# A change to a kernel

A Trainium2 kernel in raw Bass. Each change is traced through the code before it is run; then its result is given, and at the end why.

## The inputs

From the reference program:

~~~python
kernel_name = 'mk_sandwich_d1_jaxref_r4_2f2326'
~~~

The reference program's inputs, by name, type and shape:

~~~text
L0_attn_x: float32 [16, 512, 256]
L0_attn_Wk: float32 [256, 256]
L0_attn_Wv: float32 [256, 256]
L0_attn_Wr: float32 [256, 256]
L0_attn_Wo: float32 [256, 256]
L0_attn_spatial_decay: float32 [256]
L0_attn_spatial_first: float32 [256]
L0_attn_mix_k: float32 [256]
L0_attn_mix_v: float32 [256]
L0_attn_mix_r: float32 [256]
L0_ffn_gate_w: float32 [8, 256]
L0_ffn_gate_b: float32 [8]
L0_ffn_w1: float32 [8, 256, 256]
L0_ffn_b1: float32 [8, 256]
L0_ffn_w3: float32 [8, 256, 256]
L0_ffn_b3: float32 [8, 256]
L0_ffn_w2: float32 [8, 256, 256]
L0_ffn_b2: float32 [8, 256]
L0_ffn_ws1: float32 [512, 256]
L0_ffn_bs1: float32 [512]
L0_ffn_ws3: float32 [512, 256]
L0_ffn_bs3: float32 [512]
L0_ffn_ws2: float32 [256, 512]
L0_ffn_bs2: float32 [256]
~~~

## The kernel

This version passes the check below. Parts that the changes do not touch are left out, as marked.

~~~python
from contextlib import ExitStack
import concourse.bass as bass
from concourse import mybir
F32 = mybir.dt.float32
F32R = mybir.dt.float32r
ALU = mybir.AluOpType
ACT = mybir.ActivationFunctionType
P = 128
EPS = 1e-5
NOBODY = 1e9
def inside(s, n):
    return not isinstance(s, int) or 0 <= s < n
def wait(eng, sem, count):
    if not isinstance(count, int) or count > 0:
        eng.wait_ge(sem, count)
def hold(pool, scratch, held, step, *waits):
    for sem, count in waits:
        wait(pool, sem, count)
    wait(pool, held, step)
    pool.tensor_tensor(scratch[:, 0:1], scratch[:, 1:2], scratch[:, 1:2], ALU.add).then_inc(held, 1)
SCALES = 4
HALF, PER_ROW, EPSILON, MINUS_HALF = range(4)
def scale_constants(pool, consts, row, ready):
    for k, v in ((HALF, 0.5), (PER_ROW, 1.0 / row), (EPSILON, EPS), (MINUS_HALF, -0.5)):
        pool.memset(consts[:, k, :], v).then_inc(ready, 1)
    pool.wait_ge(ready, 4)
def layernorm_scales(pool, consts, stats, sums, half_diff, var, mean, rstd, ordered, s, ready, negative=False):
    pool.tensor_tensor(sums[:, :, :], stats[:, :, 1:3], stats[:, :, 4:6], ALU.add)
    pool.tensor_tensor(half_diff[:, :], stats[:, :, 1], stats[:, :, 4], ALU.subtract).then_inc(ordered, 1)
    pool.wait_ge(ordered, s * SCALES + 1)
    pool.tensor_tensor(mean[:, :], sums[:, :, 0], consts[:, MINUS_HALF if negative else HALF, :], ALU.mult)
# ... lines 32 to 40 left out
def landed(s, parity, dmas=1):
    return (s - parity + 2) * (8 * dmas)
def steps(eng, body, first, loop_first, loop_end, end):
    for i in range(first, loop_first):
        body(i, i % 2)
    with eng.Fori(loop_first // 2, loop_end // 2) as pair:
        body(pair * 2, 0)
        body(pair * 2 + 1, 1)
    for i in range(loop_end, end):
        body(i, i % 2)
def split_weights(nc, attn_w, mix, ffn_w, gate_w, w_hi, w_lo, wo_hi, wo_lo, w13, w2, gw):
    K, V, R = range(3)
    HERE, SHIFT, REST = range(3)
    CC, C = attn_w.shape[2:]
    W13 = w13["hi"].shape[1] * w13["hi"].shape[2] * w13["hi"].shape[3]
    with ExitStack() as ctx:
        def sb(name, shape, dt=F32):
            return ctx.enter_context(nc.sbuf_tensor(f"w_{name}", shape, dt))
        def sem(name):
            return ctx.enter_context(nc.semaphore(f"w_{name}"))
# ... lines 61 to 75 left out
        def words(ap):
            return ap.bitcast(F32)
        def flat(w):
            return w.rearrange("p a b n -> p (a b n)") if len(w.shape) == 4 else w.rearrange("p a n -> p (a n)")
        @block.sync
        def _(sp):
            sp.dma_start(mix_c[:, :, :], mix).then_inc(mix_in, 16)
            sp.dma_start(w_raw[:, :, :, :], attn_w).then_inc(w_in, 16)
            sp.dma_start(ffn_raw[:, :], ffn_w).then_inc(ffn_in, 16)
            sp.dma_start(gw_raw[:, :, :], gate_w).then_inc(ffn_in, 16)
        @block.scalar
        def _(act):
            act.wait_ge(ffn_in, 32)
            act.activation(flat(w13["hi"][:, :, :, :]), ffn_raw[:, 0:W13], ACT.Copy).then_inc(ffn_hi_ready, 1)
            act.activation(flat(w2["hi"][:, :, :]), ffn_raw[:, W13:], ACT.Copy).then_inc(ffn_hi_ready, 1)
            act.activation(gw["hi"][:, :, :], gw_raw[:, :, :], ACT.Copy).then_inc(ffn_hi_ready, 1)
            act.wait_ge(mixed_ready, 1)
            act.activation(w_hi[:, :, :, :], w_mixed[:, :, :, :], ACT.Copy).then_inc(hi_ready, 1)
            act.activation(wo_hi[:, :, :], w_raw[:, 3, :, :], ACT.Copy).then_inc(hi_ready, 1)
        @block.gpsimd
        def _(pool):
            pool.wait_ge(ffn_hi_ready, 3)
            pool.tensor_tensor(flat(w2["lo"][:, :, :]), ffn_raw[:, W13:], words(flat(w2["hi"][:, :, :])), ALU.subtract)
            pool.tensor_tensor(gw["lo"][:, :, :], gw_raw[:, :, :], words(gw["hi"][:, :, :]), ALU.subtract)
        @block.vector
        def _(dve):
# ... lines 102 to 113 left out
            dve.tensor_tensor(flat(w13["lo"][:, :, :, :]), ffn_raw[:, 0:W13], words(flat(w13["hi"][:, :, :, :])),
                              ALU.subtract)
            dve.wait_ge(hi_ready, 2)
            dve.tensor_tensor(w_lo[:, :, :, :], w_mixed[:, :, :, :], words(w_hi[:, :, :, :]), ALU.subtract)
            dve.tensor_tensor(wo_lo[:, :, :], w_raw[:, 3, :, :], words(wo_hi[:, :, :]), ALU.subtract)
def first_pass(nc, x, attn_w, mix, decay, first, ident, tri, ones, ffn_w, shared_biases, gate_w, gate_b, rank_start,
               earlier, region_start, numbers, logits, rank, count, x1_dram, shared_y, slots_x):
    SEQS, T, C = x.shape
    SUBS = T // P
    ROW = slots_x.shape[1]
    CC = C // P
    SHIFTED = C // 4
    Q = shared_biases.shape[2]
    E = gate_w.shape[2]
    assert CC == 2 and SUBS == 4 and 2 * SHIFTED == P and T == 512 and SEQS % 2 == 0 and Q == 4
    K, V, R = range(3)
    HERE, SHIFT, REST = range(3)
    with ExitStack() as ctx:
        def sb(name, shape, dt=F32):
            return ctx.enter_context(nc.sbuf_tensor(f"f_{name}", shape, dt))
        def psum(name, shape):
            return ctx.enter_context(nc.psum_tensor(f"f_{name}", shape, F32))
        def sem(name):
            return ctx.enter_context(nc.semaphore(f"f_{name}"))
# ... lines 138 to 145 left out
        eye = sb("eye", [P, P])
        bias = sb("bias", [P, 2, Q])
        decay_c = sb("decay_c", [P, CC])
        first_c = sb("first_c", [P, CC])
# ... lines 150 to 155 left out
        z_hi = sb("z_hi", [P, CC, T], F32R)
        z_lo = sb("z_lo", [P, CC, T], F32R)
        zs_hi = sb("zs_hi", [P, T], F32R)
        zs_lo = sb("zs_lo", [P, T], F32R)
        ek = [sb(f"ek{c}", [P, T]) for c in range(CC)]
        eku = [sb(f"eku{c}", [P, T]) for c in range(CC)]
        er = [sb(f"er{c}", [P, T]) for c in range(CC)]
        ekv = [sb(f"ekv{c}", [P, T]) for c in range(CC)]
        a_sum = [sb(f"a_sum{c}", [P, T + 1]) for c in range(CC)]
        b_sum = [sb(f"b_sum{c}", [P, T + 1]) for c in range(CC)]
        num = [sb(f"num{c}", [P, T]) for c in range(CC)]
        den = [sb(f"den{c}", [P, T]) for c in range(CC)]
        g = [sb(f"g{c}", [P, T]) for c in range(CC)]
        g_hi = sb("g_hi", [P, CC, T], F32R)
        g_lo = sb("g_lo", [P, CC, T], F32R)
        on = sb("on", [P, SUBS, C])
        x1 = [sb(f"x1{p}", [P, SUBS, C]) for p in range(2)]
        xf = [sb(f"xf{p}", [P, SUBS, ROW]) for p in range(2)]
        f_hi = [sb(f"f_hi{p}", [P, CC, T], F32R) for p in range(2)]
        f_lo = [sb(f"f_lo{p}", [P, CC, T], F32R) for p in range(2)]
        act_h = [sb(f"act_h{p}", [P, T]) for p in range(2)]
        h = [sb(f"h{p}", [P, T]) for p in range(2)]
        h_hi = sb("h_hi", [P, Q, T], F32R)
        h_lo = sb("h_lo", [P, Q, T], F32R)
        y = [sb(f"y{half}", [P, SUBS // 2, C]) for half in range(2)]
        tri_in = sb("tri_in", [P, P])
        ones_in = sb("ones_in", [P, P])
        tri_s = sb("tri", [P, P], F32R)
        ones_s = sb("ones", [P, P], F32R)
        gate_bias = sb("gate_bias", [P, E])
        start_s = sb("rank_start", [P, E])
        earlier_s = sb("earlier", [P, 1, E, E])
        number_s = sb("numbers", [P, SEQS * SUBS])
        lg = sb("lg", [P, SUBS, E])
        as_high = sb("as_high", [P, SUBS, E, E])
        before_it = sb("before_it", [P, SUBS, E])
        after_it = sb("after_it", [P, SUBS, E])
        rank_now = sb("rank_now", [P, SUBS, E])
        mask = sb("mask", [P, SUBS, E], F32R)
        pos = sb("pos", [P, SUBS, E])
        picked = [sb(f"picked{k}", [P, SUBS, E]) for k in range(2)]
        slot = [sb(f"slot{k}", [P, SUBS]) for k in range(2)]
        at = [[sb(f"at{p}{k}", [P, SUBS], mybir.dt.uint32) for k in range(2)] for p in range(2)]
# ... lines 199 to 211 left out
        h1_ps = psum("h1_ps", [P, T])
        h3_ps = psum("h3_ps", [P, T])
        turn_ps = psum("turn_ps", [P, CC, T])
        o_ps = turn_ps[:, :, :].rearrange("p a (b n) -> p (a b) n", n=C)
# ... lines 216 to 257 left out
        h_ready = sem("h_ready")
        hhi_ready = sem("hhi_ready")
        hlo_ready = sem("hlo_ready")
        y_done = sem("y_done")
        y_read = sem("y_read")
# ... lines 263 to 275 left out
        CONSTS = 11
        RANK_STEPS, PLACE_STEPS = 6, 3
        block = ctx.enter_context(nc.Block())
        LOOP = (4, SEQS - 2)
        END = SEQS + 3
        def by_tiles(rows):
            return rows.rearrange("(j p) c -> p j c", p=P)
        @block.sync
        def _(sp):
            sp.dma_start(eye[:, :], ident).then_inc(consts_in, 16)
            sp.dma_start(decay_c[:, :], decay).then_inc(consts_in, 16)
            sp.dma_start(first_c[:, :], first).then_inc(consts_in, 16)
            sp.dma_start(bias[:, :, :], shared_biases).then_inc(consts_in, 16)
            sp.dma_start(tri_in[:, :], tri).then_inc(consts_in, 16)
            sp.dma_start(ones_in[:, :], ones).then_inc(consts_in, 16)
# ... lines 291 to 328 left out
        def _(pe):
            pe.wait_ge(consts_in, 16 * CONSTS)
            def turn(s):
                if not inside(s, SEQS):
                    return
                pe.wait_ge(xn_ready, s + 1)
                wait(pe, on_ready, min(s - 1, SEQS) if isinstance(s, int) else s - 1)
                for c in range(CC):
                    for j in range(SUBS):
                        last = pe.transpose(turn_ps[:, c, j * P:(j + 1) * P], xn[:, j, c * P:(c + 1) * P], eye[:, :])
                last.then_inc(turned, 1)
# ... lines 340 to 370 left out
            def turn_xf(s, p, c):
                if not inside(s, SEQS):
                    return
                if c == 0:
                    pe.wait_ge(xf_ready, s + 1)
                    wait(pe, counts_read, s)
                    wait(pe, y_read, 2 * s - 2)
                else:
                    pe.wait_ge(flo_ready, 2 * s + 1)
                for j in range(SUBS):
                    last = pe.transpose(shared_ps[:, j * P:(j + 1) * P], xf[p][:, j, c * P:(c + 1) * P], eye[:, :])
                last.then_inc(f_turned, 1)
            def route(s, p):
                if not inside(s, SEQS):
                    return
                pe.wait_ge(flo_ready, 2 * s + 2)
                for j in range(SUBS):
                    n = 0
                    for c in range(CC):
                        for a, w in ((f_hi, gw["hi"]), (f_lo, gw["hi"]), (f_hi, gw["lo"])):
                            last = pe.matmul(logits_ps[:, j, :], a[p][:, c, j * P:(j + 1) * P], w[:, c, :],
                                             start=(n == 0), stop=(n == 5))
                            n += 1
                last.then_inc(logits_done, 1)
            def count_tokens(s):
                if not inside(s, SEQS):
                    return
                pe.wait_ge(mask_ready, s + 1)
                for j in range(SUBS):
                    for n in range(j):
                        pe.matmul(rank_ps[:, j, :], ones_s[:, :], mask[:, n, :], start=(n == 0), stop=False)
                    pe.matmul(rank_ps[:, j, :], tri_s[:, :], mask[:, j, :], start=(j == 0), stop=True)
                for n in range(SUBS):
                    last = pe.matmul(total_ps, ones_s[:, :], mask[:, n, :], start=(n == 0), stop=(n == SUBS - 1))
                last.then_inc(counted, 1)
            def inner(s, p, q):
                if not inside(s, SEQS):
                    return
                if q == 0:
                    pe.wait_ge(flo_ready, 2 * s + 2)
                for which, out, read in ((0, h1_ps, silu_ready), (1, h3_ps, h_ready)):
                    wait(pe, read, s * Q + q)
                    n = 0
# ... lines 414 to 419 left out
            def outer(s, half):
                if not inside(s, SEQS):
                    return
                if half == 0:
                    pe.wait_ge(hlo_ready, (s + 1) * Q)
                    pe.wait_ge(counts_read, min(s + 2, SEQS) if isinstance(s, int) else s + 2)
                else:
                    pe.wait_ge(y_read, 2 * s + 1)
                for j in range(SUBS // 2):
                    n = 0
                    at = (half * (SUBS // 2) + j) * P
                    for q in range(Q):
                        for a, b in ((h_hi, w2["hi"]), (h_lo, w2["hi"]), (h_hi, w2["lo"])):
                            last = pe.matmul(y_ps[:, j, :], a[:, q, at:at + P], b[:, q, :],
                                             start=(n == 0), stop=(n == 3 * Q - 1))
# ... lines 435 to 453 left out
        def _(act):
# ... lines 455 to 458 left out
            def exps(s, c):
                if not inside(s, SEQS):
                    return
                act.wait_ge(kvr_done, 2 * s + c + 1)
                wait(act, den_ready, 2 * s + c - 1)
                act.activation(ek[c][:, :], k_ps[:, :], ACT.Exp).then_inc(exps_ready, 1)
                act.activation(eku[c][:, :], k_ps[:, :], ACT.Exp, bias=u[:, c:c + 1]).then_inc(exps_ready, 1)
                act.activation(er[c][:, :], r_ps[:, :], ACT.Exp, scale=-1.0).then_inc(exps_ready, 1)
            def prepare(i, which, function):
                wait(act, warmed, 2 * (i + 1) + which)
                act.activation(warm[:, 1:2], warm[:, 0:1], function).then_inc(warmed, 1)
            def high(s):
                if not inside(s, SEQS):
                    return
                act.wait_ge(turned, s + 1)
                wait(act, kvr_done, 2 * s)
                if not isinstance(s, int) or s > 0:
                    act.wait_ge(zs_ready, 64 * s)
                act.activation(z_hi[:, :, :], turn_ps[:, :, :], ACT.Copy).then_inc(zhi_ready, 1)
            def g_high(s, c):
                if not inside(s, SEQS):
                    return
                act.wait_ge(g_ready, 2 * s + c + 1)
                wait(act, o_done, s)
                act.activation(g_hi[:, c, :], g[c][:, :], ACT.Copy).then_inc(ghi_ready, 1)
            def normalise_x1(s, p):
                if not inside(s, SEQS):
                    return
                act.wait_ge(offset_ready, s + 1)
                wait(act, sent[p], landed(s - 2, p, 2 * SUBS))
                wait(act, f_turned, 2 * s - 2)
                for j in range(SUBS):
                    last = act.activation(xf[p][:, j, 0:C], x1[p][:, j, :], ACT.Identity, bias=offset[p][:, j:j + 1],
                                          scale=rstd[LN_X1][p][:, j:j + 1])
                last.then_inc(xf_ready, 1)
            def f_high(s, p, c):
                if not inside(s, SEQS):
                    return
                act.wait_ge(f_turned, 2 * s + c + 1)
                wait(act, inner_done, (s - 1) * Q)
                wait(act, logits_done, s - 1)
                act.activation(f_hi[p][:, c, :], shared_ps[:, :], ACT.Copy).then_inc(fhi_ready, 1)
            def silu(s, q):
                if not inside(s, SEQS):
                    return
                act.wait_ge(inner_done, s * Q + q + 1)
                wait(act, h_ready, s * Q + q - 1)
                act.activation(act_h[q % 2][:, :], h1_ps[:, :], ACT.Silu, bias=bias[:, 0, q:q + 1])\
                    .then_inc(silu_ready, 1)
            def h_high(s, q):
                if not inside(s, SEQS):
                    return
                act.wait_ge(h_ready, s * Q + q + 1)
                wait(act, y_done, 2 * s)
                act.activation(h_hi[:, q, :], h[q % 2][:, :], ACT.Copy).then_inc(hhi_ready, 1)
            def read_y(s, half):
                if not inside(s, SEQS):
                    return
                act.wait_ge(y_done, 2 * s + half + 1)
                if not isinstance(s, int) or s > 0:
                    act.wait_ge(y_stored[half], 16 * s)
                act.activation(y[half][:, :, :], y_ps, ACT.Copy).then_inc(y_read, 1)
            def body(i, par):
                h_high(i - 3, 3)
                exps(i, 0)
                f_high(i - 2, par, 1)
                exps(i, 1)
                prepare(i, 0, ACT.Silu)
                silu(i - 2, 0)
                g_high(i, 0)
                read_y(i - 3, 0)
                silu(i - 2, 1)
                read_y(i - 3, 1)
                h_high(i - 2, 0)
                h_high(i - 2, 1)
                silu(i - 2, 2)
# ... lines 535 to 543 left out
        def _(dve):
# ... lines 545 to 557 left out
            def moments(k, s, p, src):
                for j in range(SUBS):
                    last = dve.bn_stats(stats[k][p][:, j, :], src[:, j, :])
                last.then_inc(stats_ready[k], 1)
            def normalise(k, s, p, out, src):
                dve.wait_ge(rstd_ready[k], s + 1)
                for j in range(SUBS):
                    last = dve.tensor_scalar(out[:, j, :], src[:, j, :], mean[k][p][:, j:j + 1],
                                             rstd[k][p][:, j:j + 1], ALU.subtract, ALU.mult)
                return last
            def moments_x(s, p):
                if inside(s, SEQS):
                    dve.wait_ge(x_loaded[p], landed(s, p))
                    moments(LN_X, s, p, x_in[p])
            def normalise_x(s, p):
                if inside(s, SEQS):
                    wait(dve, turned, s)
                    normalise(LN_X, s, p, xn, x_in[p]).then_inc(xn_ready, 1)
            def low(s):
                if inside(s, SEQS):
                    dve.wait_ge(zhi_ready, s + 1)
                    dve.tensor_tensor(z_lo[:, :, :], turn_ps[:, :, :], z_hi[:, :, :].bitcast(F32),
                                      ALU.subtract).then_inc(zlo_ready, 1)
            def scans(s, c):
                if not inside(s, SEQS):
                    return
                dve.wait_ge(exps_ready, 6 * s + 3 * c + 2)
                dve.tensor_tensor(ekv[c][:, :], ek[c][:, :], v_ps[:, :], ALU.mult).then_inc(ekv_ready, 1)
                dve.tensor_tensor(num[c][:, :], eku[c][:, :], v_ps[:, :], ALU.mult).then_inc(v_used, 1)
                wait(dve, bd_ready, 2 * s + c - 1)
                dve.tensor_tensor_scan(b_sum[c][:, 1:T + 1], ew[:, c:c + 1].to_broadcast([P, T]), ek[c][:, :],
                                       0.0, ALU.mult, ALU.add)
                dve.wait_ge(ekv_ready, 2 * s + c + 1)
                dve.tensor_tensor_scan(a_sum[c][:, 1:T + 1], ew[:, c:c + 1].to_broadcast([P, T]), ekv[c][:, :],
                                       0.0, ALU.mult, ALU.add).then_inc(scans_ready, 1)
            def denominator(s, c):
                if not inside(s, SEQS):
                    return
                dve.wait_ge(exps_ready, 6 * s + 3 * c + 3)
                dve.wait_ge(bd_ready, 2 * s + c + 1)
                dve.scalar_tensor_tensor(out=den[c][:, :], in0=er[c][:, :], scalar=1.0, in1=den[c][:, :],
                                         op0=ALU.add, op1=ALU.mult).then_inc(den_ready, 1)
            def invert(s, c, at):
                if not inside(s, SEQS):
                    return
                dve.wait_ge(den_ready, 2 * s + c + 1)
                dve.reciprocal(den[c][:, at], den[c][:, at]).then_inc(rec_ready, 1)
            def gate(s, c, n):
                if not inside(s, SEQS):
                    return
                dve.wait_ge(rec_ready, 3 * s + n)
                wait(dve, glo_ready, 2 * s + c - 1)
                dve.tensor_tensor(g[c][:, :], num[c][:, :], den[c][:, :], ALU.mult).then_inc(g_ready, 1)
            def moments_o(s, p):
                if inside(s, SEQS):
                    dve.wait_ge(o_done, s + 1)
                    moments(LN_O, s, p, o_ps)
            def normalise_o(s, p):
                if inside(s, SEQS):
                    wait(dve, x1_ready, s)
                    normalise(LN_O, s, p, on, o_ps).then_inc(on_ready, 1)
            def moments_x1(s, p):
                if inside(s, SEQS):
                    dve.wait_ge(x1_ready, s + 1)
                    moments(LN_X1, s, p, x1[p])
            def f_low(s, p, c):
                if inside(s, SEQS):
                    dve.wait_ge(fhi_ready, 2 * s + c + 1)
                    dve.tensor_tensor(f_lo[p][:, c, :], shared_ps[:, :], f_hi[p][:, c, :].bitcast(F32),
                                      ALU.subtract).then_inc(flo_ready, 1)
            def product(s, q):
                if not inside(s, SEQS):
                    return
                dve.wait_ge(silu_ready, s * Q + q + 1)
                wait(dve, hlo_ready, s * Q + q - 1)
                dve.scalar_tensor_tensor(out=h[q % 2][:, :], in0=h3_ps[:, :], scalar=bias[:, 1, q:q + 1],
                                         in1=act_h[q % 2][:, :], op0=ALU.add, op1=ALU.mult).then_inc(h_ready, 1)
            def by_rows(v, n):
                return v[:, None, :].to_broadcast([P, SUBS, n])
            def rank_experts(s):
                if not inside(s, SEQS):
                    return
                tiles = bass.ds(s * SUBS, SUBS)
                def then(ins, n):
                    ins.then_inc(ranking, 1)
                    dve.wait_ge(ranking, s * RANK_STEPS + n)
                dve.wait_ge(logits_done, s + 1)
                dve.tensor_tensor(lg[:, :, :], logits_ps, by_rows(gate_bias, E), ALU.add).then_inc(logits_read, 1)
                dve.wait_ge(logits_read, s + 1)
                then(dve.tensor_tensor(as_high[:, :, :, :], lg[:, :, None, :].to_broadcast([P, SUBS, E, E]),
                                       lg[:, :, :, None].to_broadcast([P, SUBS, E, E]), ALU.is_ge), 1)
                then(dve.tensor_tensor(as_high[:, :, :, :], as_high[:, :, :, :],
                                       earlier_s[:, :, :, :].to_broadcast([P, SUBS, E, E]), ALU.mult), 2)
                dve.tensor_reduce(before_it[:, :, :], as_high[:, :, :, :], mybir.AxisListType.X, ALU.add)
                then(dve.tensor_reduce(after_it[:, :, :], as_high[:, :, :, :].rearrange("p j a b -> p j b a"),
                                       mybir.AxisListType.X, ALU.add), 3)
                then(dve.tensor_tensor(before_it[:, :, :], before_it[:, :, :], after_it[:, :, :], ALU.subtract), 4)
                then(dve.tensor_tensor(rank_now[:, :, :], before_it[:, :, :], by_rows(start_s, E), ALU.add), 5)
                dve.tensor_scalar(mask[:, :, :], rank_now[:, :, :], 2.0, None, ALU.is_lt).then_inc(mask_ready, 1)
                dve.tensor_copy(rank[:, tiles, :], rank_now[:, :, :])
                then(dve.tensor_copy(logits[:, tiles, :], lg[:, :, :]), 6)
            def place(s, p):
                if not inside(s, SEQS):
                    return
                def then(ins, n):
                    ins.then_inc(placing, 1)
                    dve.wait_ge(placing, s * PLACE_STEPS + n)
                dve.wait_ge(counted, s + 1)
                then(dve.tensor_tensor(pos[:, :, :], rank_ps, by_rows(count, E), ALU.add), 1)
                dve.tensor_tensor(count[:, :], count[:, :], total_ps, ALU.add).then_inc(counts_read, 1)
                for k in range(2):
                    last = dve.scalar_tensor_tensor(out=picked[k][:, :, :], in0=rank_now[:, :, :], scalar=float(k),
                                                    in1=pos[:, :, :], op0=ALU.is_equal, op1=ALU.mult)
                then(last, 2)
                for k in range(2):
                    last = dve.tensor_reduce(slot[k][:, :], picked[k][:, :, :], mybir.AxisListType.X, ALU.add)
                then(last, 3)
                wait(dve, sent[p], landed(s - 2, p, 2 * SUBS))
                for k in range(2):
                    dve.tensor_copy(at[p][k][:, :], slot[k][:, :])
                dve.tensor_copy(xf[p][:, :, C + 1], slot[0][:, :])
                dve.tensor_copy(xf[p][:, :, C], number_s[:, bass.ds(s * SUBS, SUBS)]).then_inc(at_ready, 1)
            def body(i, par):
                product(i - 3, 3)
                moments_x(i + 1, 1 - par)
                f_low(i - 2, par, 1)
                scans(i, 0)
                rank_experts(i - 2)
                moments_o(i - 1, 1 - par)
                denominator(i, 0)
                invert(i, 0, slice(0, T))
                gate(i, 0, 1)
                place(i - 2, par)
                product(i - 2, 0)
                normalise_o(i - 1, 1 - par)
                normalise_x(i + 1, 1 - par)
                scans(i, 1)
                moments_x1(i - 1, 1 - par)
                product(i - 2, 1)
                denominator(i, 1)
                invert(i, 1, slice(0, T // 2))
                product(i - 2, 2)
                low(i + 1)
                invert(i, 1, slice(T // 2, T))
                gate(i, 1, 3)
                f_low(i - 1, 1 - par, 0)
            steps(dve, body, -1, *LOOP, END)
        @block.gpsimd
        def _(pool):
            scale_constants(pool, scale_c, C, consts_done)
            pool.wait_ge(zs_cleared, 1)
            pool.memset(scratch[:, :], 0.0).then_inc(scratch_ready, 1)
            pool.memset(warm[:, :], 0.0).then_inc(scratch_ready, 1)
            pool.wait_ge(scratch_ready, 1)
            def inverse_std(k, s, p):
                if not inside(s, SEQS):
                    return
                pool.wait_ge(stats_ready[k], s + 1)
                if k == LN_X1:
                    wait(pool, xf_ready, s - 1)
                layernorm_scales(pool, scale_c, stats[k][p], sums[k][p], half_diff[k][p], var[k][p], mean[k][p],
                                 rstd[k][p], scales_ordered[k], s, rstd_ready[k], negative=(k == LN_X1))
                if k == LN_X1:
                    pool.wait_ge(rstd_ready[k], s + 1)
                    pool.tensor_tensor(offset[p][:, :], mean[k][p][:, :], rstd[k][p][:, :], ALU.mult)\
                        .then_inc(offset_ready, 1)
            def running_sums(s, c):
                if not inside(s, SEQS):
                    return
                pool.wait_ge(scans_ready, 2 * s + c + 1)
                pool.tensor_tensor(num[c][:, :], num[c][:, :], a_sum[c][:, 0:T], ALU.add)
                wait(pool, g_ready, 2 * s + c - 1)
                pool.tensor_tensor(den[c][:, :], b_sum[c][:, 0:T], eku[c][:, :], ALU.add).then_inc(bd_ready, 1)
            def g_low(s, c):
                if not inside(s, SEQS):
                    return
                pool.wait_ge(ghi_ready, 2 * s + c + 1)
                pool.tensor_tensor(g_lo[:, c, :], g[c][:, :], g_hi[:, c, :].bitcast(F32), ALU.subtract)\
                    .then_inc(glo_ready, 1)
            def add_x(s, p):
                if not inside(s, SEQS):
                    return
                pool.wait_ge(on_ready, s + 1)
                pool.wait_ge(res_loaded[p], landed(s, p))
                wait(pool, x1_stored[p], landed(s - 2, p))
                wait(pool, xf_ready, s - 1)
                pool.tensor_tensor(x1[p][:, :, :], on[:, :, :], x_res[p][:, :, :], ALU.add).then_inc(x1_ready, 1)
            def h_low(s, q):
                if not inside(s, SEQS):
                    return
                pool.wait_ge(hhi_ready, s * Q + q + 1)
                pool.tensor_tensor(h_lo[:, q, :], h[q % 2][:, :], h_hi[:, q, :].bitcast(F32), ALU.subtract)\
                    .then_inc(hlo_ready, 1)
            def send(s, p, k, tiles):
                if not inside(s, SEQS):
                    return
                for j in tiles:
                    pool.indirect_dma_start(out=slots_x[:, :],
                                            out_offset=bass.IndirectOffsetOnAxis(ap=at[p][k][:, j:j + 1], axis=0),
                                            in_=xf[p][:, j, :], in_offset=None).then_inc(sent[p], 16)
            def body(i, par):
                h_low(i - 3, 3)
                send(i - 3, 1 - par, 1, (0, 1, 2, 3))
                running_sums(i, 0)
                inverse_std(LN_O, i - 1, 1 - par)
                inverse_std(LN_X, i + 1, 1 - par)
                add_x(i - 1, 1 - par)
                if inside(i - 2, SEQS):
                    hold(pool, scratch, held, i - 2, (at_ready, i - 1))
                send(i - 2, par, 0, (0, 1))
                running_sums(i, 1)
                inverse_std(LN_X1, i - 1, 1 - par)
                h_low(i - 2, 0)
# ... lines 771 to 776 left out
def expert_tiles(nc, tiles, parts, slots, dst, weights, biases, ident, own_rows, tile_of, logits, rank, gates):
    C = dst.shape[1]
    ROW = slots.shape[1]
    CC, SUBS = C // P, 4
    T = SUBS * P
    INNER = parts * P
    W13, W2 = 2 * CC * INNER, parts * C
    E = biases.shape[0]
    with ExitStack() as ctx:
        def sb(label, shape, dt=F32):
            return ctx.enter_context(nc.sbuf_tensor(f"e_{label}", shape, dt))
        def psum(label, shape):
            return ctx.enter_context(nc.psum_tensor(f"e_{label}", shape, F32))
        def sem(label):
            return ctx.enter_context(nc.semaphore(f"e_{label}"))
# ... lines 792 to 796 left out
        w2_lo = [sb(f"w2_lo{p}", [P, parts, C], F32R) for p in range(2)]
        bias = [sb(f"bias{p}", [P, 2, parts]) for p in range(2)]
        x_in = [sb(f"x_in{p}", [P, SUBS, ROW]) for p in range(2)]
        z_hi = [sb(f"z_hi{p}", [P, CC, T], F32R) for p in range(2)]
        z_lo = [sb(f"z_lo{p}", [P, CC, T], F32R) for p in range(2)]
        act_h = [sb(f"act_h{p}", [P, T]) for p in range(2)]
        h = [sb(f"h{p}", [P, T]) for p in range(2)]
        h_hi = [sb(f"h_hi{p}", [P, parts, T], F32R) for p in range(2)]
        h_lo = [sb(f"h_lo{p}", [P, parts, T], F32R) for p in range(2)]
        y = [sb(f"y{p}", [P, SUBS, C]) for p in range(2)]
        NT = logits.shape[1]
# ... lines 808 to 818 left out
        h1_ps = [psum(f"h1_ps{p}", [P, T]) for p in range(2)]
        h3_ps = [psum(f"h3_ps{p}", [P, T]) for p in range(2)]
        y_ps = psum("y_ps", [P, SUBS, C])
        shifted_ready = sem("shifted_ready")
# ... lines 823 to 837 left out
        h_ready = sem("h_ready")
        hhi_ready = sem("hhi_ready")
        hlo_ready = sem("hlo_ready")
        y_done = sem("y_done")
        y_read = sem("y_read")
# ... lines 843 to 849 left out
        LOOP = (4, tiles - tiles % 2 - 2)
        def words(ap):
            return ap.bitcast(F32)
        @block.sync
        def _(sp):
            sp.dma_start(eye[:, :], ident).then_inc(consts_in, 16)
            sp.dma_start(own_s[:, :], own_rows).then_inc(consts_in, 16)
            def body(i, par):
# ... lines 858 to 869 left out
                if inside(n, tiles):
                    p = 1 - par
                    e = sp.value_load(tile_of["expert"][0:1, bass.ds(n, 1)], min_val=0, max_val=E - 1)
                    wait(sp, h_ready, (n - 1) * parts)
                    sp.dma_start(bias[p][:, :, :], biases[bass.ds(e, 1), :, :, :]
                                 .rearrange("a p b c -> p (a b) c")).then_inc(bias_loaded[p], 16)
            steps(sp, body, -2, *LOOP, tiles)
# ... lines 877 to 879 left out
        def _(pe):
            pe.wait_ge(consts_in, 32)
            def turn(s, p):
                if not inside(s, tiles):
                    return
                pe.wait_ge(x_loaded[p], landed(s, p))
                wait(pe, zlo_ready, s)
                for c in range(CC):
                    for j in range(SUBS):
                        last = pe.transpose(turn_ps[:, c, j * P:(j + 1) * P],
                                            x_in[p][:, j, c * P:(c + 1) * P], eye[:, :])
                last.then_inc(turned, 1)
            def inner(s, p, q):
# ... lines 893 to 898 left out
                wait(pe, h_ready, s * parts + q - 1)
                for which, out in ((0, h1_ps[q % 2]), (1, h3_ps[q % 2])):
                    n = 0
                    for c in range(CC):
# ... lines 903 to 907 left out
            def outer(s, p):
                if not inside(s, tiles):
                    return
                pe.wait_ge(hlo_ready, (s + 1) * parts)
                wait(pe, y_read, s)
                pe.wait_ge(w2_split, s + 1)
                for j in range(SUBS):
                    n = 0
                    for q in range(parts):
                        for a, b in ((h_hi, w2_hi), (h_lo, w2_hi), (h_hi, w2_lo)):
                            last = pe.matmul(y_ps[:, j, :], a[p][:, q, j * P:(j + 1) * P], b[p][:, q, :],
                                             start=(n == 0), stop=(n == 3 * parts - 1))
                            n += 1
                last.then_inc(y_done, 1)
            def body(i, par):
                inner(i, par, 0)
                turn(i + 1, 1 - par)
                outer(i - 1, 1 - par)
                for q in range(1, parts):
                    inner(i, par, q)
            steps(pe, body, -1, *LOOP, tiles + 1)
        def flat(w):
            return w.rearrange("p a b n -> p (a b n)") if len(w.shape) == 4 else w.rearrange("p a n -> p (a n)")
        @block.scalar
        def _(act):
            def high_w13(s, p):
                if not inside(s, tiles):
                    return
                act.wait_ge(w_loaded[p], landed(s, p))
                wait(act, h13_done, (s - 1) * parts)
                act.activation(flat(w13_hi[p][:, :, :, :]), w_raw[p][:, 0:W13], ACT.Copy).then_inc(w13_high, 1)
            def high_w2(s, p):
                if not inside(s, tiles):
                    return
                wait(act, y_done, s - 1)
                act.activation(flat(w2_hi[p][:, :, :]), w_raw[p][:, W13:W13 + W2], ACT.Copy).then_inc(w2_high, 1)
            def high(s, p):
                if not inside(s, tiles):
                    return
                act.wait_ge(turned, s + 1)
                wait(act, h13_done, (s - 1) * parts)
                act.activation(z_hi[p][:, :, :], turn_ps[:, :, :], ACT.Copy).then_inc(zhi_ready, 1)
            def silu(s, p, q):
                if not inside(s, tiles):
                    return
                act.wait_ge(h13_done, s * parts + q + 1)
                act.wait_ge(bias_loaded[p], landed(s, p))
                wait(act, h_ready, s * parts + q - 1)
                act.activation(act_h[q % 2][:, :], h1_ps[q % 2][:, :], ACT.Silu, bias=bias[p][:, 0, q:q + 1])\
                    .then_inc(silu_ready, 1)
            def h_high(s, p, q):
                if not inside(s, tiles):
                    return
                act.wait_ge(h_ready, s * parts + q + 1)
                wait(act, y_done, s - 1)
                act.activation(h_hi[p][:, q, :], h[q % 2][:, :], ACT.Copy).then_inc(hhi_ready, 1)
            def body(i, par):
                if isinstance(i, int) and i == 1:
# ... lines 966 to 978 left out
        def _(dve):
            dve.wait_ge(consts_in, 32)
            def low(s, p):
                if inside(s, tiles):
                    dve.wait_ge(zhi_ready, s + 1)
                    dve.tensor_tensor(z_lo[p][:, :, :], turn_ps[:, :, :], words(z_hi[p][:, :, :]), ALU.subtract)\
                        .then_inc(zlo_ready, 1)
            def low_w13(s, p):
                if not inside(s, tiles):
                    return
                dve.wait_ge(w13_high, s + 1)
                dve.tensor_tensor(flat(w13_lo[p][:, :, :, :]), w_raw[p][:, 0:W13],
                                  words(flat(w13_hi[p][:, :, :, :])), ALU.subtract).then_inc(w13_split, 1)
            def low_w2(s, p):
                if not inside(s, tiles):
                    return
                dve.wait_ge(w2_high, s + 1)
                dve.tensor_tensor(flat(w2_lo[p][:, :, :]), w_raw[p][:, W13:W13 + W2],
                                  words(flat(w2_hi[p][:, :, :])), ALU.subtract).then_inc(w2_split, 1)
            def product(s, p, q):
                if not inside(s, tiles):
                    return
                dve.wait_ge(silu_ready, s * parts + q + 1)
                wait(dve, hlo_ready, s * parts + q - 1)
                dve.scalar_tensor_tensor(out=h[q % 2][:, :], in0=h3_ps[q % 2][:, :], scalar=bias[p][:, 1, q:q + 1],
                                         in1=act_h[q % 2][:, :], op0=ALU.add, op1=ALU.mult).then_inc(h_ready, 1)
            def read_y(s, p):
                if inside(s, tiles):
                    dve.wait_ge(y_done, s + 1)
                    wait(dve, y_stored[p], landed(s - 2, p, SUBS))
                    dve.tensor_copy(y[p][:, :, :], y_ps[:, :, :]).then_inc(y_read, 1)
            def make_gates():
                done = [0]
                def then(ins):
                    done[0] += 1
                    ins.then_inc(gates_ordered, 1)
                    dve.wait_ge(gates_ordered, done[0])
# ... lines 1016 to 1027 left out
            def shift_logits():
                dve.tensor_reduce(top[:, :], logits[:, :, :], mybir.AxisListType.X, ALU.max).then_inc(shifted_ready, 1)
                dve.wait_ge(shifted_ready, 1)
                dve.tensor_tensor(prob[:, :, :], logits[:, :, :], top[:, :, None].to_broadcast([P, NT, E]),
                                  ALU.subtract).then_inc(shifted_ready, 1)
            def read_rows(s, p):
                if not inside(s, tiles):
                    return
                def then(ins, n):
                    ins.then_inc(rows_ordered, 1)
                    dve.wait_ge(rows_ordered, s * 3 + n)
                then(dve.tensor_copy(start_now[:, :], tile_of["start"][:, bass.ds(s, 1)]), 1)
                then(dve.tensor_scalar(own[:, :], own_s[:, :], start_now[:, 0:1], None, ALU.add), 2)
                dve.wait_ge(x_loaded[p], landed(s, p))
                then(dve.tensor_tensor(second[:, :], own[:, :], x_in[p][:, :, C + 1], ALU.not_equal), 3)
                wait(dve, rows_kept, s - 1)
                dve.tensor_tensor(row_next[p][:, :], second[:, :], x_in[p][:, :, C], ALU.add).then_inc(rows_read, 1)
            def keep_rows(s, p):
                if inside(s, tiles):
                    dve.wait_ge(rows_read, s + 1)
                    wait(dve, y_stored[p], landed(s - 2, p, SUBS))
                    dve.tensor_copy(row_at[p][:, :], row_next[p][:, :]).then_inc(rows_kept, 1)
# ... lines 1050 to 1065 left out
        def _(pool):
            def h_low(s, p, q):
                if not inside(s, tiles):
                    return
                pool.wait_ge(hhi_ready, s * parts + q + 1)
                pool.tensor_tensor(h_lo[p][:, q, :], h[q % 2][:, :], words(h_hi[p][:, q, :]), ALU.subtract)\
                    .then_inc(hlo_ready, 1)
            def send(s, p):
                if not inside(s, tiles):
                    return
                hold(pool, scratch, held, s, (y_read, s + 1), (rows_kept, s + 1))
                for j in range(SUBS):
                    pool.indirect_dma_start(out=dst[:, :], out_offset=bass.IndirectOffsetOnAxis(ap=row_at[p][:, j:j + 1], axis=0),
                                            in_=y[p][:, j, :], in_offset=None, bounds_check=dst.shape[0] - 1,
                                            oob_is_err=False).then_inc(y_stored[p], 16)
            pool.memset(scratch[:, :], 0.0).then_inc(scratch_ready, 1)
            pool.wait_ge(scratch_ready, 1)
            def body(i, par):
                for q in range(parts):
                    h_low(i, par, q)
                send(i - 1, 1 - par)
            steps(pool, body, 0, *LOOP, tiles + 1)
def close_routing(nc, count, tile_of, limits, region_start, tile_slots, SLOT_TILE, slots_x):
    E = count.shape[1]
    TILES = tile_of["expert"].shape[1]
    STEPS = limits.shape[1]
    ROW = slots_x.shape[1]
    REGION = slots_x.shape[0] // (E + 1)
    with ExitStack() as ctx:
        def sb(label, shape, dt=F32):
            return ctx.enter_context(nc.sbuf_tensor(f"r_{label}", shape, dt))
        def sem(label):
            return ctx.enter_context(nc.semaphore(f"r_{label}"))
# ... lines 1099 to 1125 left out
            def clear(at):
                sp.dma_start(slots_x[bass.ds(at, SLOT_TILE), :].rearrange("(j p) c -> p j c", p=P), nobody[:, :, :])\
                    .then_inc(cleared, 16)
# ... lines 1129 to 1135 left out
        def _(pool):
            pool.memset(nobody[:, :, 0:ROW - 2], 0.0).then_inc(nobody_ready, 1)
            pool.memset(nobody[:, :, ROW - 2:ROW], NOBODY).then_inc(nobody_ready, 1)
# ... lines 1139 to 1141 left out
            def then(ins):
                done[0] += 1
                ins.then_inc(chain, 1)
                dve.wait_ge(chain, done[0])
# ... lines 1146 to 1171 left out
def combine(nc, x1_dram, shared, expert_y, gates, out_biases, ident, out):
    C = x1_dram.shape[1]
    SUBS = 4
    T = SUBS * P
    tiles = x1_dram.shape[0] // T
    G = gates["all"].shape[2]
    with ExitStack() as ctx:
        def sb(label, shape, dt=F32):
            return ctx.enter_context(nc.sbuf_tensor(f"c_{label}", shape, dt))
        def sem(label):
            return ctx.enter_context(nc.semaphore(f"c_{label}"))
# ... lines 1183 to 1200 left out
        gt_ps = [ctx.enter_context(nc.psum_tensor(f"c_gt_ps{p}", [P, T], F32)) for p in range(2)]
        b_ps = [ctx.enter_context(nc.psum_tensor(f"c_b_ps{p}", [P, SUBS, C], F32)) for p in range(2)]
# ... lines 1203 to 1221 left out
        LOOP = (4, tiles - 2)
        def rows(dram, i):
            return dram[bass.ds(i * T, T), :].rearrange("(j p) c -> p j c", p=P)
        @block.sync
        def _(sp):
            sp.dma_start(eye[:, :], ident).then_inc(consts_in, 16)
            sp.dma_start(b_out[:, :], out_biases).then_inc(consts_in, 16)
            def body(i, par):
                if inside(i, tiles):
                    wait(sp, sum_1, i - 1)
                    sp.dma_start(ys[par][:, :, :], rows(shared, i)).then_inc(loaded[par], 16)
                    sp.dma_start(ye[par][:, :, :, :], expert_y[bass.ds(i * (2 * T), 2 * T), :]
                                 .rearrange("(j p k) c -> p j k c", p=P, k=2)).then_inc(loaded[par], 16)
            steps(sp, body, 0, *LOOP, tiles)
            for p in range(2):
                sp.wait_ge(stored[p], 16 * (tiles // 2))
        @block.tensor
        def _(pe):
            pe.wait_ge(consts_in, 32)
            def turn(s, p):
                if not inside(s, tiles):
                    return
                pe.wait_ge(at_ready, s + 1)
                wait(pe, gt_ready, s - 1)
                for j in range(SUBS):
                    last = pe.transpose(gt_ps[p][0:G, j * P:(j + 1) * P], gates["now"][p][:, j, :], eye[:, :])
                last.then_inc(gt_turned, 1)
            def bias(s, p):
                if not inside(s, tiles):
                    return
                pe.wait_ge(gt_ready, s + 1)
                wait(pe, sum_b, s - 1)
                for j in range(SUBS):
                    last = pe.matmul(b_ps[p][:, j, :], gt[p][:, j * P:(j + 1) * P], b_out[:, :],
                                     start=True, stop=True)
                last.then_inc(b_done, 1)
            def body(i, par):
                turn(i, par)
                bias(i, par)
            steps(pe, body, 0, *LOOP, tiles)
        @block.scalar
        def _(act):
            def body(i, par):
                n = i + 1
                if inside(n, tiles):
                    act.wait_ge(gt_turned, n + 1)
                    wait(act, b_done, n - 1)
                    act.activation(gt[1 - par][:, :], gt_ps[1 - par][0:G, :], ACT.Copy).then_inc(gt_ready, 1)
                if inside(i, tiles):
                    wait(act, res_ready, i - 1)
# ... lines 1272 to 1287 left out
            def fetch(s, p):
                if not inside(s, tiles):
                    return
                wait(dve, gt_turned, s - 1)
                for k in range(2):
                    dve.tensor_copy(gate_now[p][:, k, :], gates[k][:, bass.ds(s * SUBS, SUBS)])
                dve.tensor_copy(gates["now"][p][:, :, :], gates["all"][:, bass.ds(s * SUBS, SUBS), :])\
                    .then_inc(at_ready, 1)
# ... lines 1296 to 1314 left out
            def body(i, par):
                fetch(i + 1, 1 - par)
                add(i, par)
# ... lines 1318 to 1321 left out
            def inverse_std(s, p):
                if not inside(s, tiles):
                    return
                pool.wait_ge(stats_ready, s + 1)
                layernorm_scales(pool, scale_c, stats[p], sums[p], half_diff[p], var[p], mean[p], rstd[p],
                                 scales_ordered, s, rstd_ready, negative=True)
                pool.wait_ge(rstd_ready, s + 1)
                wait(pool, normed, s - 1)
                pool.tensor_tensor(offset[p][:, :], mean[p][:, :], rstd[p][:, :], ALU.mult).then_inc(offset_ready, 1)
            def add_x1(s, p):
                if not inside(s, tiles):
                    return
                pool.wait_ge(normed, s + 1)
                wait(pool, stored[p], landed(s - 2, p))
                pool.wait_ge(x1_loaded[p], landed(s, p))
                pool.tensor_tensor(res[p][:, :, :], normal[p][:, :, :], x1[p][:, :, :], ALU.add).then_inc(res_ready, 1)
            def body(i, par):
                inverse_std(i, par)
                add_x1(i - 1, 1 - par)
            steps(pool, body, 0, *LOOP, tiles + 1)
SLOT_TILE = 512
def sandwich(nc, x, attn_w, mix, decay, first, ident, tri, ones, limits, rank_start, earlier, region_start, tile_slots, own_rows,
             ffn_w, expert_biases, shared_biases, gate_w, gate_b, out_biases, numbers, out):
    B, T, C = x.shape
    TOKENS = B * T
    E = gate_w.shape[2]
    EXPERTS_W = 6 * C * (C // P) // 2
    TILES = (2 * TOKENS + E * (SLOT_TILE - 1)) // SLOT_TILE
    assert TILES == tile_slots.shape[1]
    COLS = ffn_w.shape[1]
    x1_dram = nc.dram_tensor("x1_dram", (B, T, C), F32, kind="Internal").ap()
    slots_x = nc.dram_tensor("slots_x", ((E + 1) * (TOKENS + SLOT_TILE), C + 2), F32, kind="Internal").ap()
    expert_y = nc.dram_tensor("expert_y", (2 * TOKENS, C), F32, kind="Internal").ap()
    shared_y = nc.dram_tensor("shared_y", (TOKENS, C), F32, kind="Internal").ap()
    tokens = "b t c -> (b t) c"
    with ExitStack() as ctx:
        def sb(label, shape, dt=F32):
            return ctx.enter_context(nc.sbuf_tensor(label, shape, dt))
        NT = TOKENS // P
# ... lines 1361 to 1376 left out
def kernel(**inputs):
# ... lines 1378 to 1381 left out
    def get(name):
        return _np.asarray(inputs["L0_" + name])
    def chunked(w):
        n, m = w.shape
        return w.T.reshape(m // 128, 128, n).transpose(1, 0, 2)
    def columns(v):
        return v.reshape(-1, 128).T
# ... lines 1389 to 1418 left out
    for name in arrays:
        a = arrays[name] = _np.ascontiguousarray(arrays[name])
        args[name] = nc.dram_tensor(name, a.shape, _mybir.dt.from_np(a.dtype), kind="ExternalInput").ap()
    args["out"] = nc.dram_tensor("out", arrays["x"].shape, _mybir.dt.float32, kind="ExternalOutput").ap()
# ... lines 1423 to 1426 left out
~~~

## The check

Each version is built for the chip and then run in the instruction-level simulator with its race detector on. The run must end, and the outputs must be finite and agree with the reference within bounds. A version can fail by a data race, a semaphore race, a deadlock, NaN or inf, wrong values, a read of memory that it has not written, or a refusal by the build. The simulator fills memory that was never written with NaN and refuses most reads of bytes that still belong to an earlier tile.

## Change 1, to the kernel above

~~~diff
--- before.py
+++ after.py
@@ -174,7 +174,7 @@
         f_hi = [sb(f"f_hi{p}", [P, CC, T], F32R) for p in range(2)]
         f_lo = [sb(f"f_lo{p}", [P, CC, T], F32R) for p in range(2)]
         act_h = [sb(f"act_h{p}", [P, T]) for p in range(2)]
-        h = [sb(f"h{p}", [P, T]) for p in range(2)]
+        h = [sb(f"h{q}", [P, T]) for q in range(Q)]
         h_hi = sb("h_hi", [P, Q, T], F32R)
         h_lo = sb("h_lo", [P, Q, T], F32R)
         y = [sb(f"y{half}", [P, SUBS // 2, C]) for half in range(2)]
@@ -629,7 +629,7 @@
                 if not inside(s, SEQS):
                     return
                 dve.wait_ge(silu_ready, s * Q + q + 1)
-                wait(dve, hlo_ready, s * Q + q - 1)
+                wait(dve, hlo_ready, (s - 1) * Q + q + 1)
                 dve.scalar_tensor_tensor(out=h[q % 2][:, :], in0=h3_ps[:, :], scalar=bias[:, 1, q:q + 1],
                                          in1=act_h[q % 2][:, :], op0=ALU.add, op1=ALU.mult).then_inc(h_ready, 1)
             def by_rows(v, n):
@@ -688,10 +688,10 @@
                 invert(i, 0, slice(0, T))
                 gate(i, 0, 1)
                 place(i - 2, par)
+                normalise_o(i - 1, 1 - par)
                 product(i - 2, 0)
-                normalise_o(i - 1, 1 - par)
+                scans(i, 1)
                 normalise_x(i + 1, 1 - par)
-                scans(i, 1)
                 moments_x1(i - 1, 1 - par)
                 product(i - 2, 1)
                 denominator(i, 1)
~~~

### Trace

1. Hunks in order.
 - `h` in `first_pass`: from two to four `[P, T]` F32 tiles, named `h0` to `h3` (`Q == 4`).
 - `product`: the count waited for on `hlo_ready` goes from `s * Q + q - 1` to `(s - 1) * Q + q + 1`. The output operand stays `h[q % 2]`.
 - DVE `body`: `normalise_o(i - 1)` moves ahead of `product(i - 2, 0)`, and `scans(i, 1)` moves ahead of `normalise_x(i + 1)`.

2. Allocation. Two extra tiles take 2 x 512 x 4 = 4096 bytes per partition. The total cannot be formed, since many allocations and `sandwich` are partly left out. Shape and dtype are unchanged, so no operand becomes illegal. The indices in use are still 0 and 1: `product` writes `h[q % 2]`, `h_high` reads `h[q % 2]`, and `h_low` reads `h[q % 2]`. `h2` and `h3` are never touched, so no unwritten byte is read.

3. The new count, by hand, with Q = 4.
 - s=0: q=0..3 give -3, -2, -1, 0. The helper `wait` drops all four. The old counts were -1, 0, 1, 2.
 - s=4: new 13, 14, 15, 16; old 15, 16, 17, 18.
 - Last s=SEQS-1: every new count is again below the old one by 2.
 The old count for q=2 is `4s + 1`, which means `h_low(s, 0)` has finished reading `h[0]`. The new count `4s - 1` only means `h_low(s - 1, 2)` has finished. It fits a four-tile rotation, but the indexing is still a two-tile one.

4. Does anything else order `h_low(s, 0)` before `product(s, 2)`, which overwrites `h[0]`?
 - `product(s, 2)` waits `silu_ready >= 4s + 3`. `silu(s, 2)` waits `inner_done >= 4s + 3` and `h_ready >= 4s + 1`. Neither counts Pool's read.
 - ACT issues `h_high(i - 2, 0)` and `h_high(i - 2, 1)` before `silu(i - 2, 2)`. The Trainium skill's PSUM page calls ScalarE's queue strict FIFO. That supports the ACT read side, but it says nothing of Pool.
 - `inner(s, p, 2)` waits on `silu_ready` and `h_ready`. Its middle lines are left out; the printed read waits name no Pool semaphore.

5. DVE's own earlier waits could cover it. Between `product(i - 2, 1)` and `product(i - 2, 2)` stand `denominator(i, 1)`, waiting `bd_ready >= 2i + 2`, and `invert`, waiting `den_ready`. Pool raises `bd_ready` to 2i+2 in `running_sums(i, 1)`, which its body issues before `inverse_std(LN_X1, ...)` and `h_low(i - 2, 0)`. That signal therefore precedes the read. At i=2: `h_low(0, 0)` reads `h[0]` after `hhi_ready >= 1`, while `product(0, 2)` writes `h[0]` with no wait on `hlo_ready`. The two accesses are on different engines and nothing printed orders them.

6. Other pairs. `product(s, 3)` against `h_low(s, 1)` on `h[1]` has new count 4s against the old 4s+2, the same gap; the Pool lines after `h_low(i - 2, 0)` are left out. `product(s, 0)` against `h_low(s - 1, 2)`: DVE has passed `denominator(i, 0)`, whose `bd_ready` comes from `running_sums(i, 0)`, queued after `h_low(i - 3, 3)` on Pool. That pair still has a path if Pool's completions follow its queue.

7. Can the reordering deadlock? `scans(i, 1)` needs `exps_ready >= 6i + 5`, thus `exps(i, 1)`. ACT issues `exps(i, 1)` before `silu(i - 2, 0)`, and the old DVE order put `product(i - 2, 0)`, which needs that silu, before `normalise_x(i + 1)`. So in the steady state `exps(i, 1)` already could not depend on `normalise_x(i + 1)`. PE's body is left out, but this closes that cycle. The `bd_ready >= 2i` wait inside `scans` is met by `running_sums(i - 1, 1)`.

8. `normalise_o(i - 1)` needs `rstd_ready[LN_O] >= i`; Pool's `inverse_std(LN_O, i - 1)` follows `h_low(i - 3, 3)`, fed by `product(i - 3, 3)` at the head of the DVE body, and does not need `product(i - 2, 0)`. Its `x1_ready >= i - 1` comes from the previous trip. No cycle.

9. Weighing. The missing order from step 5 exists for each sequence from s=0, whatever the timing. Wrong `h_lo` values would be its consequence and come second to the race detector. Lack of space is a small residual risk, and a hang is unlikely. The forecast is a data race on `h[0]` between DVE's `product(s, 2)` and Pool's `h_low(s, 0)`.

Verdict before the run: it fails with a data race (chance of passing: 4 in 100).

### Result

The version failed with a data race.

~~~text
RaceCondition: Single-core race (core 0)
WRITE(f_h0) without proper synchronization with prior op READ(f_h0) which is Pool instruction #109, but this WRITE is only synchronized with Pool instructions through #98.
Prior Instruction I-4351 :  PL TensorTensor wait:S[f_hhi_ready]>=1 out=[dt.float32r@f_h_lo_set:[[2048, 128], [1, 512]]] in=[dt.float32@f_h0_set:[[512, 128], [1, 512]], dt.float32@f_h_hi_set:[[2048, 128], [1, 512]]] op=AluOpType.subtract  update:S[f_hlo_ready]++1
Current Instruction I-3330 : DVE TensorScalarPtr wait:S[f_silu_ready]>=3 out=[dt.float32@f_h0_set:[[512, 128], [1, 512]]] in=[dt.float32@f_h3_ps_set:[[512, 128], [1, 512]], dt.float32@f_bias_set+6:[[8, 128], [1, 1]], dt.float32@f_act_h0_set:[[512, 128], [1, 512]]] op0=AluOpType.add reverse0=False op1=AluOpType.mult reverse1=False apply_transpose=False is_tensor_scalar_addr=False is_scalar_tensor_tensor=True is_tensor_tensor_scan=False negate_second_output=False  update:S[f_h_ready]++1
~~~

## Trying a fix

Step 5 found this fault: `f_h0` is written by DVE with `f_silu_ready`>=3, `product(0, 2)`, over Pool's #109 read, `h_low(0, 0)`; DVE is synchronized only through #98. The new count fits four tiles, so all three `h[q % 2]` operands must become `h[q]`.

~~~diff
--- before.py
+++ after.py
@@ -511,5 +511,5 @@
                 act.wait_ge(h_ready, s * Q + q + 1)
                 wait(act, y_done, 2 * s)
-                act.activation(h_hi[:, q, :], h[q % 2][:, :], ACT.Copy).then_inc(hhi_ready, 1)
+                act.activation(h_hi[:, q, :], h[q][:, :], ACT.Copy).then_inc(hhi_ready, 1)
             def read_y(s, half):
                 if not inside(s, SEQS):
@@ -631,5 +631,5 @@
                 dve.wait_ge(silu_ready, s * Q + q + 1)
                 wait(dve, hlo_ready, (s - 1) * Q + q + 1)
-                dve.scalar_tensor_tensor(out=h[q % 2][:, :], in0=h3_ps[:, :], scalar=bias[:, 1, q:q + 1],
+                dve.scalar_tensor_tensor(out=h[q][:, :], in0=h3_ps[:, :], scalar=bias[:, 1, q:q + 1],
                                          in1=act_h[q % 2][:, :], op0=ALU.add, op1=ALU.mult).then_inc(h_ready, 1)
             def by_rows(v, n):
@@ -747,5 +747,5 @@
                     return
                 pool.wait_ge(hhi_ready, s * Q + q + 1)
-                pool.tensor_tensor(h_lo[:, q, :], h[q % 2][:, :], h_hi[:, q, :].bitcast(F32), ALU.subtract)\
+                pool.tensor_tensor(h_lo[:, q, :], h[q][:, :], h_hi[:, q, :].bitcast(F32), ALU.subtract)\
                     .then_inc(hlo_ready, 1)
             def send(s, p, k, tiles):
~~~

`product(s, q)` now reuses only the tile of `product(s - 1, q)`. Its wait for `(s - 1) * Q + q + 1` covers `h_low(s - 1, q)`, which itself waited for `h_high(s - 1, q)`. Both readers are covered, and s=0 needs no wait. No tile is added beyond those the failing version already allocated. The remaining risk is the moved DVE calls, whose partners in PE's body are left out; their printed waits show no cycle, so a pass is likely. Chance of passing: 91 in 100.

The patched version passed the check.

The pass confirms the three-operand patch together with the moved DVE calls, which no run tested alone; the patched version was not run on a chip. It cures the fault: writer and both readers now use the tile that the relaxed count frees. It adds no wait and gives up no part of the change. The `h[q % 2]` lines in `expert_tiles` rightly stay, since that rotation keeps its own count and two tiles.

## Why change 1 failed

The rule comes from the code and the race report: a reuse wait must count the last reader of the buffer under its actual index, unless another path already orders that reader before the write. Before the change, `s * Q + q - 1` counted the `h_low` of two calls back, for q >= 2 `h_low(s, q - 2)`, the last reader of a two-tile rotation. The Trainium skill's architecture page calls unsynchronised access to one memory by parallel engines a real hazard; a chip could produce a wrong `h_lo`, but the failing version was not run on one.

The trace in hindsight. Step 3 found the mismatch between count and index, and step 5 decided the case with the right pair. The recounts in steps 3, 5 and 6 hold.

Step 6 claims too much for `product(s, 0)`. For s = SEQS - 2 and s = SEQS - 1 its trip has i >= SEQS, where `denominator(i, 0)` returns at `inside` and waits for nothing, so the path it names does not exist there. For s = SEQS - 2 the wait on `rstd_ready` in `normalise_o(i - 1)` gives another one. The verdict does not rest on that pair.

Steps 4, 6 and 7 touched left-out lines of `inner`, of Pool's body and of PE's body, and each of them said so. The result settles that the unseen lines give no order for the pair of step 5. The patched version keeps the DVE reordering and the four tiles, and its pass settles the doubts about deadlock and space.

To carry over. When a change adds buffers to a rotation and relaxes the reuse wait to match, check that the writer and every reader index by the new depth. Put the first reused buffer through the wait by hand, including counts that the helper drops.
